# A change to a kernel

A Trainium2 kernel in Tile for eight cores. Each change is traced through the code before it is run; then its result is given, and at the end why.

## The inputs

From the reference program:

~~~python
kernel_name = 'mk_hybrid_d1_jaxref_r8_0cd0e3'
~~~

The reference program's inputs, by name, type and shape, before any split over the cores:

~~~text
L0_attn_a_x: bfloat16 [4, 512, 128]
L0_attn_a_proj_w: bfloat16 [2, 128, 512]
L0_attn_a_proj_b: bfloat16 [2, 512]
L0_attn_a_reto_w: bfloat16 [2, 128, 128]
L0_attn_a_reto_b: bfloat16 [2, 128]
L0_attn_a_ln1_g: bfloat16 [2, 128]
L0_attn_a_ln1_b: bfloat16 [2, 128]
L0_attn_a_ln2_g: bfloat16 [2, 128]
L0_attn_a_ln2_b: bfloat16 [2, 128]
L0_attn_a_ffn1_w: bfloat16 [2, 128, 512]
L0_attn_a_ffn1_b: bfloat16 [2, 512]
L0_attn_a_ffn2_w: bfloat16 [2, 512, 128]
L0_attn_a_ffn2_b: bfloat16 [2, 128]
L0_attn_a_lnf_g: bfloat16 [128]
L0_attn_a_lnf_b: bfloat16 [128]
L0_attn_b_Wq: bfloat16 [16, 128, 8]
L0_attn_b_Wk: bfloat16 [16, 128, 8]
L0_attn_b_Wv: bfloat16 [16, 128, 8]
L0_attn_b_Wo: bfloat16 [128, 128]
L0_attn_b_bo: bfloat16 [128]
L0_ffn_gate_w: bfloat16 [128, 8]
L0_ffn_w1: bfloat16 [8, 128, 512]
L0_ffn_w3: bfloat16 [8, 128, 512]
L0_ffn_w2: bfloat16 [8, 512, 128]
~~~

## The kernel

This version passes the check below.

~~~python
import numpy as np
import ml_dtypes
from concourse import mybir
import concourse.bass as bass
AF = mybir.ActivationFunctionType
ALU = mybir.AluOpType
AX = mybir.AxisListType
F32 = mybir.dt.float32
BF = mybir.dt.bfloat16
HF = mybir.dt.float16
NEG = -1e30
EPS = 1e-5
def input_shard_spec():
    return {"L0_attn_a_x": (("core_a", "core_b"), None, None)}
def _tables():
    gamma = np.float32(1.0) - np.float32(2.0) ** (-5.0 - np.arange(16, dtype=np.float32))
    g = np.repeat(gamma.astype(np.float64), 8)
    hd = np.arange(128)
    r = np.arange(128)
    var = ((hd[:, None] % 32) // 8 == np.arange(4)[None, :]).astype(np.float64)
    block = (hd[:, None] // 8 == hd[None, :] // 8).astype(np.float64)
    ident = np.eye(128)
    tri = (r[None, :] >= r[:, None]).astype(np.float64)
    onesexp = np.broadcast_to((np.arange(32)[None, :] // 8 == np.arange(4)[:, None]).astype(np.float64).reshape(1, 128), (128, 128))
    wvmask = np.broadcast_to(var.T.reshape(1, 512), (128, 512))
    cb = np.concatenate([ident, tri, block, onesexp, wvmask], axis=1)
    pb, pf = [], []
    for half in (0, 1):
        oA, pA, oB, pB = half, 1 - half, 3 - half, 2 + half
        fA, fB = float(half == 1), float(half == 0)
        pos = lambda c: c * 128 + r
        tq = np.stack([g[:, None] ** pos(c)[None, :] for c in (oA, oB)], 1).reshape(128, 256)
        tk = np.stack([g[:, None] ** -pos(c)[None, :].astype(float) for c in (oA, oB)], 1).reshape(128, 1, 256)
        tk = (tk * var[:, :, None]).reshape(128, 1024)
        tkn = np.stack([s * g[None, :] ** -pos(c)[:, None].astype(float) for c, s in ((oA, 1), (pA, 1), (oB, 1), (pB, fB))], 1).reshape(128, 512)
        sc = np.stack([np.full(128, fA), np.full(128, fB)], 1)
        pf.append(np.concatenate([tq, tk, tkn, var, sc], axis=1))
        causal_n = np.where(r[None, :] <= r[:, None], 0.0, NEG)
        causal_t = causal_n.T
        flA = np.full((128, 128), 0.0 if half == 1 else NEG)
        flB = np.full((128, 128), 0.0 if half == 0 else NEG)
        pb.append(np.concatenate([causal_n, flA, causal_n, flB, causal_t, flA, causal_t, flB, block * fA], axis=1))
    return (cb.astype(ml_dtypes.bfloat16), np.stack(pb).astype(ml_dtypes.bfloat16), np.stack(pf).astype(np.float32))
def kernel(tc, ins, outs):
    nc = tc.nc
    V, S, T, G, SP = nc.vector, nc.scalar, nc.tensor, nc.gpsimd, nc.sync
    out = outs[0]
    I = {k.replace("L0_attn_a_", "a_").replace("L0_attn_b_", "b_").replace("L0_ffn_", "f_"): v for k, v in ins.items()}
    cb_np, pb_np, pf_np = _tables()
    cb_d, pb_d, pf_d = nc.inline_tensor(cb_np, "cb"), nc.inline_tensor(pb_np, "pb"), nc.inline_tensor(pf_np, "pf")
    pid = nc.partition_id()
    half = pid % 2
    peer = (pid // 2) * 2 + (1 - half)
    groups = [list(range(8))]
    with (
        tc.sbuf_pool(name="const", bufs=1) as cp,
        tc.sbuf_pool(name="work", bufs=2) as wp,
        tc.psum_pool(name="pbig", bufs=3) as pbig,
        tc.psum_pool(name="psm", bufs=2) as psm,
    ):
        def big():
            return pbig.tile([128, 1024], F32, name="big", tag="big")
        def small():
            return psm.tile([128, 512], F32, name="sm", tag="sm")
        def smallb():
            return psm.tile([128, 512], BF, name="smb", tag="sm")
        def smallh():
            return psm.tile([128, 512], HF, name="smh", tag="sm")
        def load(shape, dt, src, name, eng=SP):
            t = cp.tile(shape, dt, name=name)
            eng.dma_start(out=t[:], in_=src)
            return t
        x0 = cp.tile([128, 4, 128], BF, name="x0")
        xd = I["a_x"][0]
        for s, off in enumerate((half, 1 - half, 3 - half, half + 2)):
            SP.dma_start(out=x0[:, s, :], in_=xd[bass.ds(off * 128, 128), :])
        cb = load(list(cb_np.shape), BF, cb_d[:, :], "cbt", S)
        vec = cp.tile([16, 128], BF, name="vec")
        for k, nm in enumerate(("a_ln1_g", "a_ln1_b", "a_ln2_g", "a_ln2_b")):
            S.dma_start(out=vec[2 * k:2 * k + 2, :], in_=I[nm][:, :])
        S.dma_start(out=vec[8:16, :], in_=I["a_proj_b"][:, :].rearrange("l (c d) -> (l c) d", c=4))
        pw = load([128, 2, 512], BF, I["a_proj_w"][:, :, :].rearrange("l d f -> d l f"), "pw")
        pf = load([128, pf_np.shape[2]], F32, pf_d[bass.ds(half, 1), :, :].rearrange("o p f -> p (o f)"), "pft")
        pb = load([128, pb_np.shape[2]], BF, pb_d[bass.ds(half, 1), :, :].rearrange("o p f -> p (o f)"), "pbt")
        brow = {}
        for nm, w in (("a_proj_b", 512), ("a_reto_b", 128), ("a_ffn1_b", 512), ("a_ffn2_b", 128)):
            t = cp.tile([1, 2, w], BF, name=nm + "row")
            SP.dma_start(out=t[:], in_=I[nm][:, :].unsqueeze(0))
            brow[nm] = t
        rw = load([128, 2, 128], BF, I["a_reto_w"][:, :, :].rearrange("l d f -> d l f"), "rw")
        f1 = load([128, 2, 512], BF, I["a_ffn1_w"][:, :, :].rearrange("l d f -> d l f"), "f1")
        f2 = load([128, 2, 4, 128], BF, I["a_ffn2_w"][:, :, :].rearrange("l (p c) d -> p l c d", c=4), "f2")
        lnf = cp.tile([128, 2, 128], BF, name="lnf")
        SP.dma_start(out=lnf[:, 0, :], in_=I["a_lnf_g"][:].unsqueeze(0).broadcast_to([128, 128]))
        SP.dma_start(out=lnf[:, 1, :], in_=I["a_lnf_b"][:].unsqueeze(0).broadcast_to([128, 128]))
        gwb = load([128, 8], BF, I["f_gate_w"][:, :], "gwb")
        w1 = load([128, 8, 512], BF, I["f_w1"][:, :, :].rearrange("e d f -> d e f"), "w1")
        w3 = load([128, 8, 512], BF, I["f_w3"][:, :, :].rearrange("e d f -> d e f"), "w3")
        w2 = load([128, 8, 4, 128], BF, I["f_w2"][:, :, :].rearrange("e (p c) d -> p e c d", c=4), "w2")
        wqkv = cp.tile([128, 3, 16, 8], BF, name="wqkv")
        for k, nm in enumerate(("b_Wq", "b_Wk", "b_Wv")):
            SP.dma_start(out=wqkv[:, k, :, :], in_=I[nm][:, :, :].rearrange("h d k -> d h k"))
        wo = load([128, 128], BF, I["b_Wo"][:, :], "wo")
        bo = load([1, 128], BF, I["b_bo"][:].unsqueeze(0), "bo")
        identb, tri, block = cb[:, 0:128], cb[:, 128:256], cb[:, 256:384]
        idh = cp.tile([128, 128], HF, name="idh")
        V.tensor_copy(idh[:], identb)
        ident = idh[:]
        onesexp = cb[:, 384:512].rearrange("p (i c) -> p i c", i=4)
        wvmask = cb[:, 512:1024].rearrange("p (i c) -> p i c", i=4)
        tq = pf[:, 0:256]
        tk = pf[:, 256:1280].rearrange("p (i n) -> p i n", i=4)
        tkn = pf[:, 1280:1792].rearrange("p (s c) -> p s c", s=4)
        hvar = pf[:, 1792:1796]
        fA, fB = pf[:, 1796:1797], pf[:, 1797:1798]
        mN = pb[:, 0:512].rearrange("p (t c) -> p t c", t=2)
        mT = pb[:, 512:1024].rearrange("p (t c) -> p t c", t=2)
        blockA = pb[:, 1024:1152]
        ones = cp.tile([1, 512], BF, name="ones")
        V.memset(ones[:], 1.0)
        vt = smallb()
        T.transpose(vt[:, 0:16], vec[:], identb[0:16, 0:16])
        vT = cp.tile([128, 16], F32, name="vT")
        V.tensor_copy(vT[:], vt[:, 0:16])
        hb = cp.tile([128, 2], F32, name="hb")
        V.tensor_scalar(hb[:], vT[:, 8:16].rearrange("p (l c) -> p l c", l=2)[:, :, 3], 0.5, None, ALU.mult)
        wvx = cp.tile([128, 3, 4, 128], BF, name="wvx")
        bvx = cp.tile([1, 2, 4, 128], BF, name="bvx")
        for l in range(2):
            V.tensor_tensor(wvx[:, l], pw[:, l, 256:384].unsqueeze(1).broadcast_to([128, 4, 128]), wvmask, ALU.mult)
            V.tensor_tensor(bvx[:, l], brow["a_proj_b"][:, l, 256:384].unsqueeze(1).broadcast_to([1, 4, 128]), wvmask[0:1], ALU.mult)
        mhalf = cp.tile([128, 4], F32, name="mhalf")
        V.memset(mhalf[:], -0.5)
        def rsqrt(o, v, n):
            ve = wp.tile([128, n], F32, name="ve%d" % n, tag="ve")
            V.tensor_scalar(ve[:], v, EPS, None, ALU.add)
            G.tensor_tensor(o, ve[:], mhalf[:, 0:n], ALU.pow)
        def ln_stats(x, n, tag):
            st = wp.tile([128, n, 6], F32, name="st" + tag, tag="st")
            mv = wp.tile([128, n, 2], F32, name="mv" + tag, tag="mv")
            for t in range(n):
                V.bn_stats(st[:, t, :], x[:, t, :])
            for t in range(n):
                V.bn_aggr(mv[:, t, :], st[:, t, :])
            rs = wp.tile([128, n], F32, name="rs" + tag, tag="rs")
            rsqrt(rs[:], mv[:, :, 1], n)
            return mv, rs
        def normalize(x, mv, rs, n, dt, tag):
            xh = wp.tile([128, n, 128], dt, name="xh" + tag, tag="xh" + str(dt))
            for t in range(n):
                V.tensor_scalar(xh[:, t, :], x[:, t, :], mv[:, t, 0:1], rs[:, t:t + 1], ALU.subtract, ALU.mult)
            return xh
        mv, rs = ln_stats(x0, 4, "0")
        xr = cp.tile([128, 2, 128], F32, name="xr")
        for t in range(2):
            V.tensor_scalar(xr[:, t, :], x0[:, 2 * t, :], mv[:, 2 * t, 0:1], rs[:, 2 * t:2 * t + 1], ALU.subtract, ALU.mult)
        vr = wp.tile([128, 4], F32, name="vr")
        V.tensor_tensor(vr[:], mv[:, :, 1], rs[:], ALU.mult)
        V.tensor_tensor(vr[:], vr[:], rs[:], ALU.mult)
        rsqrt(vr[:], vr[:], 4)
        V.tensor_tensor(vr[:], vr[:], rs[:], ALU.mult)
        xh = normalize(x0, mv, vr, 4, HF, "l0")
        ubuf = cp.tile([128, 2, 128], BF, name="ubuf")
        uall = cp.tile([128, 8, 256], BF, name="uall")
        for l in range(2):
            nt = 4 if l == 0 else 2
            if l == 1:
                mv, rs = ln_stats(xr, 2, "a1")
                xh = normalize(xr, mv, rs, 2, HF, "a1")
            pt = smallh()
            for t in range(nt):
                T.transpose(pt[:, t * 128:(t + 1) * 128], xh[:, t, :], ident)
            xT = wp.tile([128, nt, 128], HF, name="xT%d" % l)
            V.tensor_scalar(xT[:], pt[:, 0:nt * 128].rearrange("p (t n) -> p t n", t=nt), vT[:, l:l + 1], vT[:, 2 + l:3 + l], ALU.mult, ALU.add)
            own = [0, 2] if l == 0 else [0, 1]
            xo_ap = xT[:, 0::2, :] if l == 0 else xT[:]
            pbias = lambda c: vT[:, 8 + 4 * l + c:9 + 4 * l + c]
            qk = big()
            T.matmul(qk[:, 0:256], lhsT=pw[:, l, 0:128], rhs=xo_ap, start=True, stop=True)
            T.matmul(qk[:, 512:768], lhsT=pw[:, l, 128:256], rhs=xo_ap, start=True, stop=True)
            T.matmul(qk[:, 256:512], lhsT=pw[:, l, 384:512], rhs=xo_ap, start=True, stop=True)
            qT = wp.tile([128, 256], BF, name="qT")
            V.scalar_tensor_tensor(qT[:], qk[:, 0:256], pbias(0), tq, ALU.add, ALU.mult)
            kx = wp.tile([128, 4, 256], BF, name="kx")
            V.scalar_tensor_tensor(kx[:], qk[:, 512:768].unsqueeze(1).broadcast_to([128, 4, 256]), pbias(1), tk, ALU.add, ALU.mult)
            xob = wp.tile([128, 256], HF, name="xob")
            S.activation(xob[:], qk[:, 256:512], AF.Identity, bias=pbias(3))
            th = wp.tile([128, 256], HF, name="th")
            S.activation(th[:], qk[:, 256:512], AF.Tanh, bias=hb[:, l:l + 1], scale=0.5)
            gt = wp.tile([128, 256], HF, name="gt")
            V.scalar_tensor_tensor(gt[:], th[:], 1.0, xob[:], ALU.add, ALU.mult)
            kn = wp.tile([128, nt, 128], BF, name="kn%d" % l)
            vn = wp.tile([128, nt, 128], HF, name="vn%d" % l)
            for t in range(nt):
                if l == 0 and t == 2:
                    continue
                pk = small()
                T.matmul(pk[:, 0:256], lhsT=xT[:, t, :], rhs=pw[:, l, 128:384], start=True, stop=False)
                T.matmul(pk[:, 0:256], lhsT=ones[:, 0:128], rhs=brow["a_proj_b"][:, l, 128:384], start=False, stop=True)
                slot = t if l == 0 else 2 * t
                V.tensor_tensor(kn[:, t, :], pk[:, 0:128], tkn[:, slot, :], ALU.mult)
                S.copy(vn[:, t, :], pk[:, 128:256])
            vx = wp.tile([128, 2, 4, 128], HF, name="vx")
            for t in range(2):
                pv = small()
                T.matmul(pv[:], lhsT=xT[:, own[t], :], rhs=wvx[:, l], start=True, stop=False)
                T.matmul(pv[:], lhsT=ones[:, 0:128], rhs=bvx[:, l], start=False, stop=True)
                S.copy(vx[:, t], pv[:].rearrange("p (i c) -> p i c", i=4))
            sA = wp.tile([128, 128], BF, name="sA")
            sB = wp.tile([128, 128], BF, name="sB")
            if l == 0:
                pu = small()
                T.matmul(pu[:, 0:128], lhsT=kn[:, 1, :], rhs=vn[:, 1, :], start=True, stop=True)
                T.matmul(pu[:, 128:256], lhsT=kn[:, 0, :], rhs=vn[:, 0, :], start=True, stop=False)
                T.matmul(pu[:, 128:256], lhsT=kn[:, 1, :], rhs=vn[:, 1, :], start=False, stop=False)
                T.matmul(pu[:, 128:256], lhsT=kn[:, 3, :], rhs=vn[:, 3, :], start=False, stop=True)
                V.tensor_tensor(sA[:], pu[:, 0:128], blockA, ALU.mult)
                V.tensor_tensor(sB[:], pu[:, 128:256], block, ALU.mult)
            else:
                pu = small()
                for t in range(2):
                    T.matmul(pu[:, t * 128:(t + 1) * 128], lhsT=kn[:, t, :], rhs=vn[:, t, :], start=True, stop=True)
                V.tensor_tensor(ubuf[:], pu[:, 0:256].rearrange("p (t c) -> p t c", t=2), block.unsqueeze(1).broadcast_to([128, 2, 128]), ALU.mult)
                with tc.collective(replica_groups=groups, shared_outs=[uall[:]], sems=1, stream="u") as cc:
                    (recv,) = cc.sems
                    n = cc.remote_dma_broadcast_einops(uall[:], ubuf[:].rearrange("p t c -> p (t c)"), remote_sem=recv, repeat="R p f -> S p R f")
                    cc.wait_inc(recv, n, acquire=[uall[:]])
            scT = wp.tile([128, 2, 4, 4, 128], HF, name="scT")
            for t in range(2):
                for jp in range(2):
                    ps = big()
                    for i in range(4):
                        for jj in range(2):
                            j = 2 * jp + jj
                            T.matmul(ps[:, jj * 512 + i * 128: jj * 512 + (i + 1) * 128], lhsT=kx[32 * j:32 * j + 32, i, t * 128:(t + 1) * 128], rhs=qT[32 * j:32 * j + 32, t * 128:(t + 1) * 128], start=True, stop=True)
                    V.tensor_tensor(scT[:, t, 2 * jp:2 * jp + 2].rearrange("p j i n -> p (j i) n"), ps[:].rearrange("p (a n) -> p a n", n=128), tri.unsqueeze(1).broadcast_to([128, 8, 128]), ALU.mult)
            ret = small()
            for t in range(2):
                for i in range(4):
                    for j in range(4):
                        T.matmul(ret[32 * j:32 * j + 32, t * 128:(t + 1) * 128], lhsT=vx[:, t, i, 32 * j:32 * j + 32], rhs=scT[:, t, j, i, :], start=(t == 0 and i == 0), stop=False, skip_group_check=True, tile_position=(0, 32 * j))
            if l == 1:
                rB = wp.tile([128, 256], BF, name="rB")
                V.tensor_copy(rB[:], uall[:, bass.ds(peer, 1), :].rearrange("p o f -> p (o f)"))
                V.tensor_scalar(sA[:], rB[:, 0:128], fA, None, ALU.mult)
                V.tensor_tensor(sB[:], rB[:, 0:128], ubuf[:, 0, :], ALU.add)
                V.scalar_tensor_tensor(sB[:], rB[:, 128:256], fB, sB[:], ALU.mult, ALU.add)
            T.matmul(ret[:, 0:128], lhsT=sA[:], rhs=qT[:, 0:128], start=False, stop=True, skip_group_check=True)
            T.matmul(ret[:, 128:256], lhsT=sB[:], rhs=qT[:, 128:256], start=False, stop=True, skip_group_check=True)
            gd = wp.tile([128, 256], HF, name="gd")
            V.scalar_tensor_tensor(gd[:], ret[:, 0:256], 0.5, gt[:], ALU.mult, ALU.mult)
            po = small()
            for t in range(2):
                T.matmul(po[:, t * 128:(t + 1) * 128], lhsT=gd[:, t * 128:(t + 1) * 128], rhs=rw[:, l, :], start=True, stop=False)
                T.matmul(po[:, t * 128:(t + 1) * 128], lhsT=ones[:, 0:128], rhs=brow["a_reto_b"][:, l, :], start=False, stop=True)
            V.tensor_tensor(xr[:], po[:, 0:256].rearrange("p (t c) -> p t c", t=2), xr[:], ALU.add)
            mv, rs = ln_stats(xr, 2, "f%d" % l)
            xh2 = normalize(xr, mv, rs, 2, HF, "f%d" % l)
            pt = smallh()
            for t in range(2):
                T.transpose(pt[:, t * 128:(t + 1) * 128], xh2[:, t, :], ident)
            xT2 = wp.tile([128, 256], HF, name="xT2")
            V.tensor_scalar(xT2[:], pt[:, 0:256], vT[:, 4 + l:5 + l], vT[:, 6 + l:7 + l], ALU.mult, ALU.add)
            hh = wp.tile([128, 4, 256], HF, name="hh")
            f1v = f1[:, l, :].rearrange("p (q c) -> p c q", c=4)
            b1v = brow["a_ffn1_b"][:, l, :].rearrange("p (q c) -> p c q", c=4)
            ph = big()
            for c in range(4):
                T.matmul(ph[:, c * 256:(c + 1) * 256], lhsT=f1v[:, c, :], rhs=xT2[:], start=True, stop=False)
                T.matmul(ph[:, c * 256:(c + 1) * 256], lhsT=b1v[:, c, :], rhs=ones[:, 0:256], start=False, stop=True)
                if c % 2 == 1:
                    S.activation(hh[:, c - 1:c + 1, :], ph[:, (c - 1) * 256:(c + 1) * 256].rearrange("p (c n) -> p c n", c=2), AF.Gelu)
            pf2 = small()
            for t in range(2):
                for c in range(4):
                    T.matmul(pf2[:, t * 128:(t + 1) * 128], lhsT=hh[:, c, t * 128:(t + 1) * 128], rhs=f2[:, l, c, :], start=(c == 0), stop=False)
                T.matmul(pf2[:, t * 128:(t + 1) * 128], lhsT=ones[:, 0:128], rhs=brow["a_ffn2_b"][:, l, :], start=False, stop=True)
            V.tensor_tensor(xr[:], pf2[:, 0:256].rearrange("p (t c) -> p t c", t=2), xr[:], ALU.add)
        mv, rs = ln_stats(xr, 2, "lf")
        xhf = normalize(xr, mv, rs, 2, F32, "lf")
        x1 = cp.tile([128, 2, 128], F32, name="x1")
        V.tensor_tensor(xhf[:], xhf[:], lnf[:, 0:1, :].broadcast_to([128, 2, 128]), ALU.mult)
        V.tensor_tensor(xhf[:], xhf[:], lnf[:, 1:2, :].broadcast_to([128, 2, 128]), ALU.add)
        V.tensor_tensor(x1[:], xhf[:], x0[:, 0::2, :], ALU.add)
        def moe(x, odt, nm):
            mv, rs = ln_stats(x, 2, nm)
            xh = normalize(x, mv, rs, 2, HF, nm)
            pt = smallh()
            for t in range(2):
                T.transpose(pt[:, t * 128:(t + 1) * 128], xh[:, t, :], ident)
            xT = wp.tile([128, 256], HF, name="xTm")
            V.tensor_copy(xT[:], pt[:, 0:256])
            pl = small()
            for t in range(2):
                T.matmul(pl[:, t * 8:(t + 1) * 8], lhsT=xT[:, t * 128:(t + 1) * 128], rhs=gwb[:], start=True, stop=True)
            lg = wp.tile([128, 2, 8], F32, name="lg")
            V.tensor_copy(lg[:], pl[:, 0:16].rearrange("p (t e) -> p t e", t=2))
            mx = wp.tile([128, 2, 8], F32, name="mx")
            for t in range(2):
                V.max(out=mx[:, t, :], in_=lg[:, t, :])
            sm = wp.tile([128, 2], F32, name="smid")
            V.tensor_tensor(sm[:], mx[:, :, 0], mx[:, :, 1], ALU.add)
            df = wp.tile([128, 2, 8], F32, name="df")
            for t in range(2):
                V.tensor_scalar(df[:, t, :], lg[:, t, :], 2.0, sm[:, t:t + 1], ALU.mult, ALU.subtract)
            tg = wp.tile([128, 2, 8], F32, name="tg")
            S.activation(tg[:], df[:], AF.Tanh, scale=0.5)
            ge = wp.tile([128, 2, 8], F32, name="ge")
            for t in range(2):
                V.tensor_scalar(ge[:, t, :], lg[:, t, :], mx[:, t, 1:2], None, ALU.is_ge)
            gate = wp.tile([128, 2, 8], HF, name="gate")
            V.scalar_tensor_tensor(gate[:].rearrange("p t e -> p (t e)"), tg[:].rearrange("p t e -> p (t e)"), 1.0, ge[:].rearrange("p t e -> p (t e)"), ALU.add, ALU.mult)
            xg = wp.tile([128, 8, 256], HF, name="xg")
            acc = small()
            def gates(q):
                pg = big()
                for e4 in range(4):
                    e = 4 * q + e4
                    for t in range(2):
                        T.matmul(pg[:, e4 * 256 + t * 128: e4 * 256 + (t + 1) * 128], lhsT=gate[:, t, e:e + 1].broadcast_to([128, 128]), rhs=ident, start=True, stop=True)
                V.tensor_tensor(xg[:, 4 * q:4 * q + 4, :], pg[:].rearrange("p (e n) -> p e n", e=4), xT[:].unsqueeze(1).broadcast_to([128, 4, 256]), ALU.mult)
            def up(e, w, rhs):
                p = big()
                wv = w[:, e, :].rearrange("p (q c) -> p c q", c=4)
                for c in range(4):
                    T.matmul(p[:, c * 256:(c + 1) * 256], lhsT=wv[:, c, :], rhs=rhs, start=True, stop=True)
                return p
            sil = wp.tile([128, 8, 1024], HF, name="sil", bufs=1)
            hs = wp.tile([128, 8, 4, 256], HF, name="hs", bufs=1)
            def silu(e):
                a = up(e, w1, xT[:])
                S.activation(sil[:, e, :], a[:], AF.Silu)
            def down(e):
                for t in range(2):
                    for c in range(4):
                        T.matmul(acc[:, t * 128:(t + 1) * 128], lhsT=hs[:, e, c, t * 128:(t + 1) * 128], rhs=w2[:, e, c, :], start=(e == 0 and t == 0 and c == 0), stop=(e == 7 and c == 3), skip_group_check=True)
            silu(0)
            silu(1)
            gates(0)
            gates(1)
            for e in range(8):
                b = up(e, w3, xg[:, e, :])
                V.tensor_tensor(hs[:, e].rearrange("p c n -> p (c n)"), b[:], sil[:, e, :], ALU.mult)
                if e + 2 < 8:
                    silu(e + 2)
                if e > 0:
                    down(e - 1)
            down(7)
            xo = cp.tile([128, 2, 128], odt, name="xo" + nm)
            V.scalar_tensor_tensor(xo[:].rearrange("p t c -> p (t c)"), acc[:, 0:256], 0.5, x[:].rearrange("p t c -> p (t c)"), ALU.mult, ALU.add)
            return xo
        x2 = moe(x1, F32, "m0")
        V.tensor_tensor(wvx[:, 2], wqkv[:, 2].rearrange("p h k -> p (h k)").unsqueeze(1).broadcast_to([128, 4, 128]), wvmask, ALU.mult)
        pwo = smallb()
        T.transpose(pwo[:, 0:128], wo[:], identb)
        woT = cp.tile([128, 128], BF, name="woT")
        V.tensor_copy(woT[:], pwo[:, 0:128])
        mv, rs = ln_stats(x2, 2, "at")
        xh = normalize(x2, mv, rs, 2, HF, "at")
        pt = smallh()
        for t in range(2):
            T.transpose(pt[:, t * 128:(t + 1) * 128], xh[:, t, :], ident)
        xTo = cp.tile([128, 2, 128], HF, name="xTo")
        V.tensor_copy(xTo[:], pt[:, 0:256].rearrange("p (t n) -> p t n", t=2))
        xall = cp.tile([128, 8, 256], HF, name="xall")
        with tc.collective(replica_groups=groups, shared_outs=[xall[:]], sems=1, stream="x") as cc:
            (recv,) = cc.sems
            n = cc.remote_dma_broadcast_einops(xall[:], xTo[:].rearrange("p t n -> p (t n)"), remote_sem=recv, repeat="R p f -> S p R f")
            cc.wait_inc(recv, n, acquire=[xall[:]])
        xTp = cp.tile([128, 2, 128], HF, name="xTp")
        pq = small()
        T.matmul(pq[:, 0:256], lhsT=wqkv[:, 0].rearrange("p h k -> p (h k)"), rhs=xTo[:], start=True, stop=True)
        qT = cp.tile([128, 256], HF, name="qTb")
        S.copy(qT[:], pq[:, 0:256])
        kT = cp.tile([128, 4, 128], HF, name="kTb")
        kx = cp.tile([128, 4, 4, 128], HF, name="kxb")
        vx = cp.tile([128, 4, 4, 128], HF, name="vxb")
        def kv(src, o):
            pk = small()
            T.matmul(pk[:, 0:256], lhsT=wqkv[:, 1].rearrange("p h k -> p (h k)"), rhs=src[:], start=True, stop=True)
            S.copy(kT[:, o::2, :], pk[:, 0:256].rearrange("p (t n) -> p t n", t=2))
            for i in range(4):
                V.tensor_scalar(kx[:, i, o::2, :], kT[:, o::2, :], hvar[:, i:i + 1], None, ALU.mult)
            for t in range(2):
                pv = small()
                T.matmul(pv[:], lhsT=src[:, t, :], rhs=wvx[:, 2], start=True, stop=True)
                S.copy(vx[:, 2 * t + o], pv[:].rearrange("p (i c) -> p i c", i=4))
        kv(xTo, 0)
        V.tensor_copy(xTp[:].rearrange("p t n -> p (t n)"), xall[:, bass.ds(peer, 1), :].rearrange("p o f -> p (o f)"))
        kv(xTp, 1)
        nd = small()
        first = [True] * 4
        for t in range(2):
            nb = 2 if t == 0 else 4
            W = nb * 128
            tcols = slice(t * 128, (t + 1) * 128)
            for i in range(4):
                nmx = wp.tile([128, 4], BF, name="nmx", tag="nmx", bufs=3)
                for jp in range(2):
                    ps = big()
                    for jj in range(2):
                        j = 2 * jp + jj
                        T.matmul(ps[:, jj * 512:jj * 512 + W], lhsT=qT[32 * j:32 * j + 32, tcols], rhs=kx[32 * j:32 * j + 32, i, 0:nb, :], start=True, stop=False)
                    for jj in range(2):
                        T.matmul(ps[:, jj * 512 + W - 256:jj * 512 + W], lhsT=ident, rhs=mN[:, t, :], start=False, stop=True)
                    V.tensor_reduce(nmx[:, 2 * jp:2 * jp + 2], ps[:].rearrange("p (a n) -> p a n", a=2)[:, :, 0:W], AX.X, ALU.max, negate=True)
                pT = wp.tile([128, 4, 512], HF, name="pT", tag="pT", bufs=2)
                for jp in range(2):
                    ps = big()
                    for jj in range(2):
                        j = 2 * jp + jj
                        for b in range(nb):
                            T.matmul(ps[:, jj * 512 + b * 128:jj * 512 + (b + 1) * 128], lhsT=kx[32 * j:32 * j + 32, i, b, :], rhs=qT[32 * j:32 * j + 32, tcols], start=(b == 0), stop=False, skip_group_check=True)
                    for jj in range(2):
                        T.matmul(ps[:, jj * 512 + W - 256:jj * 512 + W], lhsT=ident, rhs=mT[:, t, :], start=False, stop=False, skip_group_check=True)
                        j = 2 * jp + jj
                        T.matmul(ps[:, jj * 512:jj * 512 + W], lhsT=nmx[:, j:j + 1].broadcast_to([128, 128]), rhs=ident.unsqueeze(1).broadcast_to([128, nb, 128]), start=False, stop=True, skip_group_check=True)
                    S.activation(pT[:, 2 * jp:2 * jp + 2, 0:W], ps[:].rearrange("p (a n) -> p a n", a=2)[:, :, 0:W], AF.Exp, scale=float(1.0 / np.sqrt(8.0)))
                for b in range(nb):
                    for j in range(4):
                        T.matmul(nd[32 * j:32 * j + 32, t * 128:(t + 1) * 128], lhsT=vx[:, b, i, 32 * j:32 * j + 32], rhs=pT[:, j, b * 128:(b + 1) * 128], start=first[j], stop=False, skip_group_check=True, tile_position=(0, 32 * j))
                        first[j] = False
                        T.matmul(nd[32 * j:32 * j + 32, 256 + t * 128:256 + (t + 1) * 128], lhsT=onesexp[:, i, :], rhs=pT[:, j, b * 128:(b + 1) * 128], start=False, stop=(t == 1 and i == 3 and b == nb - 1), skip_group_check=True, tile_position=(0, 32 * j))
        rc = wp.tile([128, 256], F32, name="rc")
        V.reciprocal(rc[:], nd[:, 256:512])
        ao = wp.tile([128, 256], HF, name="ao")
        V.tensor_tensor(ao[:], nd[:, 0:256], rc[:], ALU.mult)
        po = small()
        for t in range(2):
            T.matmul(po[:, t * 128:(t + 1) * 128], lhsT=ao[:, t * 128:(t + 1) * 128], rhs=woT[:], start=True, stop=False)
            T.matmul(po[:, t * 128:(t + 1) * 128], lhsT=ones[:, 0:128], rhs=bo[:], start=False, stop=True)
        x3 = cp.tile([128, 2, 128], F32, name="x3")
        V.tensor_tensor(x3[:], po[:, 0:256].rearrange("p (t c) -> p t c", t=2), x2[:], ALU.add)
        x4 = moe(x3, BF, "m1")
        oall = cp.tile([128, 8, 256], BF, name="oall")
        with tc.collective(replica_groups=groups, shared_outs=[oall[:]], sems=1, stream="o") as cc:
            (recv,) = cc.sems
            n = cc.remote_dma_broadcast_einops(oall[:], x4[:].rearrange("p t n -> p (t n)"), remote_sem=recv, repeat="R p f -> S p R f")
            cc.wait_inc(recv, n, acquire=[oall[:]])
        ov = oall[:].rearrange("p (b h) (t d) -> p b h t d", h=2, t=2)
        od = out[:, :, :].rearrange("b (c p) d -> p b c d", p=128)
        for h in range(2):
            SP.dma_start(out=od[:, :, h, :], in_=ov[:, :, h, 0, :])
            S.dma_start(out=od[:, :, 3 - h, :], in_=ov[:, :, h, 1, :])
~~~

## The check

Each version is built for the chip and then run in the instruction-level simulator with its race detector on. The run must end, and the outputs must be finite and agree with the reference within bounds. A version can fail by a data race, a semaphore race, a deadlock, NaN or inf, wrong values, a read of memory that it has not written, or a refusal by the build. The simulator fills memory that was never written with NaN and refuses most reads of bytes that still belong to an earlier tile. Tile gives a tile its slot at its first write; tiles of one tag take their slots in the order in which the code first writes them, while other ready work may be reordered; a deadlock over slots is found when the kernel is built.

## Change 1, to the kernel above

~~~diff
--- before.py
+++ after.py
@@ -34,12 +34,16 @@
         tk = (tk * var[:, :, None]).reshape(128, 1024)
         tkn = np.stack([s * g[None, :] ** -pos(c)[:, None].astype(float) for c, s in ((oA, 1), (pA, 1), (oB, 1), (pB, fB))], 1).reshape(128, 512)
         sc = np.stack([np.full(128, fA), np.full(128, fB)], 1)
-        pf.append(np.concatenate([tq, tk, tkn, var, sc], axis=1))
+        aug = np.zeros((128, 5))
+        aug[9::32, 0] = -60000.0
+        aug[10::32, 1] = -60000.0
+        aug[8::32, 2:5] = 1.0
+        aug[9::32, 3] = 60000.0 * (half == 0)
+        aug[10::32, 4] = 60000.0 * (half == 1)
+        pf.append(np.concatenate([tq, tk, tkn, aug, sc], axis=1))
         causal_n = np.where(r[None, :] <= r[:, None], 0.0, NEG)
         causal_t = causal_n.T
-        flA = np.full((128, 128), 0.0 if half == 1 else NEG)
-        flB = np.full((128, 128), 0.0 if half == 0 else NEG)
-        pb.append(np.concatenate([causal_n, flA, causal_n, flB, causal_t, flA, causal_t, flB, block * fA], axis=1))
+        pb.append(np.concatenate([causal_n, causal_t, block * fA], axis=1))
     return (cb.astype(ml_dtypes.bfloat16), np.stack(pb).astype(ml_dtypes.bfloat16), np.stack(pf).astype(np.float32))
 def kernel(tc, ins, outs):
     nc = tc.nc
@@ -111,11 +115,10 @@
         tq = pf[:, 0:256]
         tk = pf[:, 256:1280].rearrange("p (i n) -> p i n", i=4)
         tkn = pf[:, 1280:1792].rearrange("p (s c) -> p s c", s=4)
-        hvar = pf[:, 1792:1796]
-        fA, fB = pf[:, 1796:1797], pf[:, 1797:1798]
-        mN = pb[:, 0:512].rearrange("p (t c) -> p t c", t=2)
-        mT = pb[:, 512:1024].rearrange("p (t c) -> p t c", t=2)
-        blockA = pb[:, 1024:1152]
+        aug = lambda c: pf[:, 1792 + c:1793 + c]
+        fA, fB = pf[:, 1797:1798], pf[:, 1798:1799]
+        mN, mT = pb[:, 0:128], pb[:, 128:256]
+        blockA = pb[:, 256:384]
         ones = cp.tile([1, 512], BF, name="ones")
         V.memset(ones[:], 1.0)
         vt = smallb()
@@ -351,6 +354,11 @@
             return xo
         x2 = moe(x1, F32, "m0")
         V.tensor_tensor(wvx[:, 2], wqkv[:, 2].rearrange("p h k -> p (h k)").unsqueeze(1).broadcast_to([128, 4, 128]), wvmask, ALU.mult)
+        wx = cp.tile([128, 2, 4, 128], BF, name="wx")
+        G.memset(wx[:], 0.0)
+        for k in range(2):
+            for i in range(4):
+                G.tensor_copy(wx[:, k, i].rearrange("p (j c) -> p j c", j=4)[:, :, 0:8], wqkv[:, k].rearrange("p (j i) d -> p i j d", i=4)[:, i])
         pwo = smallb()
         T.transpose(pwo[:, 0:128], wo[:], identb)
         woT = cp.tile([128, 128], BF, name="woT")
@@ -368,59 +376,87 @@
             n = cc.remote_dma_broadcast_einops(xall[:], xTo[:].rearrange("p t n -> p (t n)"), remote_sem=recv, repeat="R p f -> S p R f")
             cc.wait_inc(recv, n, acquire=[xall[:]])
         xTp = cp.tile([128, 2, 128], HF, name="xTp")
-        pq = small()
-        T.matmul(pq[:, 0:256], lhsT=wqkv[:, 0].rearrange("p h k -> p (h k)"), rhs=xTo[:], start=True, stop=True)
-        qT = cp.tile([128, 256], HF, name="qTb")
-        S.copy(qT[:], pq[:, 0:256])
-        kT = cp.tile([128, 4, 128], HF, name="kTb")
+        qx = cp.tile([128, 4, 2, 128], HF, name="qx")
+        qx2 = cp.tile([128, 4, 2, 128], HF, name="qx2")
         kx = cp.tile([128, 4, 4, 128], HF, name="kxb")
         vx = cp.tile([128, 4, 4, 128], HF, name="vxb")
-        def kv(src, o):
-            pk = small()
-            T.matmul(pk[:, 0:256], lhsT=wqkv[:, 1].rearrange("p h k -> p (h k)"), rhs=src[:], start=True, stop=True)
-            S.copy(kT[:, o::2, :], pk[:, 0:256].rearrange("p (t n) -> p t n", t=2))
+        nmx = cp.tile([128, 8, 128], HF, name="nmx")
+        V.memset(nmx[:], 0.0)
+        def proj(w, src):
+            p = big()
             for i in range(4):
-                V.tensor_scalar(kx[:, i, o::2, :], kT[:, o::2, :], hvar[:, i:i + 1], None, ALU.mult)
+                T.matmul(p[:, i * 256:(i + 1) * 256], lhsT=wx[:, w, i], rhs=src[:], start=True, stop=True)
+            return p[:].rearrange("p (i t n) -> p i t n", i=4, t=2)
+        def vproj(src, o):
             for t in range(2):
                 pv = small()
                 T.matmul(pv[:], lhsT=src[:, t, :], rhs=wvx[:, 2], start=True, stop=True)
-                S.copy(vx[:, 2 * t + o], pv[:].rearrange("p (i c) -> p i c", i=4))
-        kv(xTo, 0)
+                V.tensor_copy(vx[:, 2 * t + o], pv[:].rearrange("p (i c) -> p i c", i=4))
+        p = proj(0, xTo)
+        for t in range(2):
+            V.tensor_scalar(qx[:, :, t, :], p[:, :, t, :], aug(t), None, ALU.add)
+        p = proj(1, xTo)
+        S.activation(kx[:, :, 0::2, :], p, AF.Identity, bias=aug(2))
+        vproj(xTo, 0)
         V.tensor_copy(xTp[:].rearrange("p t n -> p (t n)"), xall[:, bass.ds(peer, 1), :].rearrange("p o f -> p (o f)"))
-        kv(xTp, 1)
+        p = proj(1, xTp)
+        for t in range(2):
+            S.activation(kx[:, :, 2 * t + 1, :], p[:, :, t, :], AF.Identity, bias=aug(3 + t))
+        vproj(xTp, 1)
         nd = small()
         first = [True] * 4
-        for t in range(2):
-            nb = 2 if t == 0 else 4
+        grp = [(t, i) for t in range(2) for i in range(4)]
+        def pass1(g):
+            t, i = grp[g]
+            nb = 2 + 2 * t
             W = nb * 128
-            tcols = slice(t * 128, (t + 1) * 128)
-            for i in range(4):
-                nmx = wp.tile([128, 4], BF, name="nmx", tag="nmx", bufs=3)
-                for jp in range(2):
-                    ps = big()
-                    for jj in range(2):
-                        j = 2 * jp + jj
-                        T.matmul(ps[:, jj * 512:jj * 512 + W], lhsT=qT[32 * j:32 * j + 32, tcols], rhs=kx[32 * j:32 * j + 32, i, 0:nb, :], start=True, stop=False)
-                    for jj in range(2):
-                        T.matmul(ps[:, jj * 512 + W - 256:jj * 512 + W], lhsT=ident, rhs=mN[:, t, :], start=False, stop=True)
-                    V.tensor_reduce(nmx[:, 2 * jp:2 * jp + 2], ps[:].rearrange("p (a n) -> p a n", a=2)[:, :, 0:W], AX.X, ALU.max, negate=True)
-                pT = wp.tile([128, 4, 512], HF, name="pT", tag="pT", bufs=2)
-                for jp in range(2):
-                    ps = big()
-                    for jj in range(2):
-                        j = 2 * jp + jj
-                        for b in range(nb):
-                            T.matmul(ps[:, jj * 512 + b * 128:jj * 512 + (b + 1) * 128], lhsT=kx[32 * j:32 * j + 32, i, b, :], rhs=qT[32 * j:32 * j + 32, tcols], start=(b == 0), stop=False, skip_group_check=True)
-                    for jj in range(2):
-                        T.matmul(ps[:, jj * 512 + W - 256:jj * 512 + W], lhsT=ident, rhs=mT[:, t, :], start=False, stop=False, skip_group_check=True)
-                        j = 2 * jp + jj
-                        T.matmul(ps[:, jj * 512:jj * 512 + W], lhsT=nmx[:, j:j + 1].broadcast_to([128, 128]), rhs=ident.unsqueeze(1).broadcast_to([128, nb, 128]), start=False, stop=True, skip_group_check=True)
-                    S.activation(pT[:, 2 * jp:2 * jp + 2, 0:W], ps[:].rearrange("p (a n) -> p a n", a=2)[:, :, 0:W], AF.Exp, scale=float(1.0 / np.sqrt(8.0)))
+            per = 4 if t == 0 else 2
+            for jp in range(4 // per):
+                ps = big()
+                for jj in range(per):
+                    j = jp * per + jj
+                    T.matmul(ps[:, jj * W:(jj + 1) * W], lhsT=qx[32 * j:32 * j + 32, i, t, :], rhs=kx[32 * j:32 * j + 32, i, 0:nb, :], start=(jj * W % 512 == 0), stop=False, skip_group_check=True)
+                for jj in range(per):
+                    T.matmul(ps[:, (jj + 1) * W - 256:(jj + 1) * W - 128], lhsT=identb, rhs=mN, start=False, stop=True, skip_group_check=True)
+                j = jp * per
+                V.tensor_reduce(nmx[:, g, 32 * j + 8::32][:, 0:per], ps[:].rearrange("p (a n) -> p a n", n=W), AX.X, ALU.max, negate=True)
+        def pass2(g):
+            t, i = grp[g]
+            nb = 2 + 2 * t
+            W = nb * 128
+            per = 4 if t == 0 else 2
+            pq = small()
+            T.matmul(pq[:, 0:128], lhsT=wx[:, 0, i], rhs=xTo[:, t, :], start=True, stop=False)
+            T.matmul(pq[:, 0:128], lhsT=nmx[:, g, :], rhs=ident, start=False, stop=True)
+            S.activation(qx2[:, i, t, :], pq[:, 0:128], AF.Identity, bias=aug(t))
+            pT = wp.tile([128, 4, W], HF, name="pT%d" % t, tag="pT", bufs=3)
+            for jp in range(4 // per):
+                ps = big()
                 for b in range(nb):
-                    for j in range(4):
-                        T.matmul(nd[32 * j:32 * j + 32, t * 128:(t + 1) * 128], lhsT=vx[:, b, i, 32 * j:32 * j + 32], rhs=pT[:, j, b * 128:(b + 1) * 128], start=first[j], stop=False, skip_group_check=True, tile_position=(0, 32 * j))
-                        first[j] = False
-                        T.matmul(nd[32 * j:32 * j + 32, 256 + t * 128:256 + (t + 1) * 128], lhsT=onesexp[:, i, :], rhs=pT[:, j, b * 128:(b + 1) * 128], start=False, stop=(t == 1 and i == 3 and b == nb - 1), skip_group_check=True, tile_position=(0, 32 * j))
+                    for jj in range(per):
+                        j = jp * per + jj
+                        T.matmul(ps[:, jj * W + b * 128:jj * W + (b + 1) * 128], lhsT=kx[32 * j:32 * j + 32, i, b, :], rhs=qx2[32 * j:32 * j + 32, i, t, :], start=(b == 0 and jj * W % 512 == 0), stop=False, skip_group_check=True)
+                for jj in range(per):
+                    T.matmul(ps[:, (jj + 1) * W - 256:(jj + 1) * W - 128], lhsT=identb, rhs=mT, start=False, stop=True, skip_group_check=True)
+                S.activation(pT[:, jp * per:(jp + 1) * per], ps[:].rearrange("p (a n) -> p a n", n=W), AF.Exp, scale=float(1.0 / np.sqrt(8.0)))
+            return pT
+        def av(g, pT):
+            t, i = grp[g]
+            nb = 2 + 2 * t
+            for b in range(nb):
+                for j in range(4):
+                    T.matmul(nd[32 * j:32 * j + 32, t * 128:(t + 1) * 128], lhsT=vx[:, b, i, 32 * j:32 * j + 32], rhs=pT[:, j, b * 128:(b + 1) * 128], start=first[j], stop=False, skip_group_check=True, tile_position=(0, 32 * j))
+                    first[j] = False
+                for j in range(4):
+                    T.matmul(nd[32 * j:32 * j + 32, 256 + t * 128:256 + (t + 1) * 128], lhsT=onesexp[:, i, :], rhs=pT[:, j, b * 128:(b + 1) * 128], start=False, stop=(t == 1 and i == 3 and b == nb - 1), skip_group_check=True, tile_position=(0, 32 * j))
+        pTs = {}
+        for g in range(10):
+            if g < 8:
+                pass1(g)
+            if 1 <= g <= 8:
+                pTs[g - 1] = pass2(g - 1)
+            if g >= 2:
+                av(g - 2, pTs[g - 2])
         rc = wp.tile([128, 256], F32, name="rc")
         V.reciprocal(rc[:], nd[:, 256:512])
         ao = wp.tile([128, 256], HF, name="ao")
~~~

### Trace

1. The diff, hunk by hunk.
   - Tables: `pf` replaces the 4 `var` columns with 5 `aug` columns. `pb` drops the `flA`/`flB` blocks and shrinks to 384 columns.
   - Views: `aug(c)` is column 1792+c, `fA`/`fB` are columns 1797/1798, and `mN`, `mT`, `blockA` are re-sliced.
   - `wx` [128,2,4,128] BF: GpSimd memset plus 8 copies from `wqkv`.
   - Projections: `qx`, `kx` and `vx`, through `proj` (tag `big`) and `vproj` (tag `sm`); `qx2` and `nmx` are allocated here.
   - Attention: `pass1`, `pass2` and `av` pipelined over 8 groups. For t=0, one `big` tile of two banks holds four heads instead of two.
   - Tag `pT` goes from 2 to 3 buffers.

2. Table offsets. 256+1024+512 = 1792, `aug` takes 1792..1796, and `sc` takes 1797 and 1798, which matches `fA, fB = pf[:, 1797:1798], pf[:, 1798:1799]`. `pb` is causal_n 0:128, causal_t 128:256, block 256:384, and the views match. This closes.

3. `wx`. `"p (j i) d -> p i j d"` with i=4 takes head h=4j+i, and the copy puts its 8 dims at columns 32j..32j+7. The old `var` selected h%4==i in quadrant j, so the head set is the same. Columns 32j+8..31 come from `G.memset(wx[:], 0.0)`. The copies overlap the memset's bytes, so Tile tracks that dependency. All operands are in SBUF, so GpSimd is legal.

4. Does the arithmetic mask replace `flA`/`flB`?
   - For t=0, `qx` has -60000 at rows 9, 41, 73, 105. Slot 1 of `kx` gets `aug(3)`, which is 60000 at those rows when half==0.
   - For t=1, row 10 of each quadrant pairs with `aug(4)` on slot 3 when half==1.
   - The old masks were NEG for slot 1 when half==0 and for slot 3 when half==1, so they agree.
   - Cross terms: t=1 queries have row 9 equal to 0, so slot 1 is not masked for them.
   - 60000 is exact in fp16 (1875·32). The product, -3.6e9, is in fp32 PSUM and is finite. Exp gives 0.

5. The maximum. `nmx[:, g, 32 * j + 8::32][:, 0:per]` is columns 8, 40, 72, 104 for t=0, and 8, 40 then 72, 104 for t=1. The other columns come from the memset to 0. `T.matmul(pq[:, 0:128], lhsT=nmx[:, g, :], rhs=ident, ...)` places -max at rows 32j+8. `kx` has 1.0 there through `aug(2)` and `aug(3 + t)`, since `aug[8::32, 2:5] = 1.0`. The subtraction is therefore correct. The -max shift is common to a query's keys and cancels in num/den.

6. Causal block position. With t=0, W=256, `(jj + 1) * W - 256` is 0, 256, 512, 768, which is slot 0 of each head. With t=1, W=512, it is 256 and 768, which is slot 2. Both are the own blocks. Every column of `ps` is written (4·256 or 2·512), so the reduce and the Exp read no unwritten word.

7. Flags. For t=0 in `pass1`, `start=(jj * W % 512 == 0)` is true for jj=0 and 2. By the Trainium skill's PSUM page, first_mm clears the bits of the whole bank, so jj=1 finds clear bits and overwrites. That holds if jj=0 comes first, as written. Numerically this closes.

8. Which array rows feed one bank? In `pass1` at g=0 (t=0, i=0):
   - jj=0: `lhsT=qx[0:32, 0, 0, :]`, output `ps[:, 0:256]`, bank 0, row tile 0.
   - jj=1: `qx[32:64, ...]`, output `ps[:, 256:512]`, bank 0, row tile 32.
   - jj=2: row tile 64, bank 1. jj=3: row tile 96, bank 1.

   K is 32 and the start partitions differ, so these are distinct row tiles. All write partitions 0..127 of the bank. The removed code used `jj * 512`, so each row tile had a bank of its own even when W was 256. The `scT` loop does the same.

9. Does anything order jj=0 against jj=1? Both are on TensorE, write disjoint columns and read different partitions, and no other engine's instruction lies between them. The Trainium skill's PSUM page says different row tiles cannot access one PSUM bank at the same time, that software must synchronize them, and that two such writes into one bank × quadrant raise the collision. The TensorE page says matmuls of different row groups run concurrently, with starts about 4 ns apart. Queue order of completion is therefore no protection. Tile gives two TensorE instructions queue order only, and its bank safety excludes exactly two row tiles in one bank. No semaphore separates them, and the K=128 mask matmul with `identb` comes only after all four. The suspicion does not close.

10. `pass2` for t=0 repeats it. At b=0, jj=0 writes columns 0:128 and jj=1 writes 256:384, both in bank 0, from row tiles 0 and 32. At b=1 they write 128:256 and 384:512. The groups are g=0..3. For t=1, jj=0 and jj=1 are in banks 0 and 1, so g=4..7 are free of it.

11. Remaining TensorE sites. `av` uses K=128 with column tiles at 32j, which write disjoint partitions, and its first write of each column tile has `first[j]` true. `proj` uses K=128 with single-matmul groups, so two `start=True` in one bank lose nothing. The two `pq` matmuls are K=128 as well.

12. Slots. `sm` has 2: after `nd`'s first write in `av(0)`, `nd` holds one slot and the `pq` tiles pass through the other, each freed by its activation. `big` has 3, each freed by its reduce or Exp. `pT` has 3: at g=2, pT(1) is written before `av(0)` releases pT(0), so two are live. The last trips, g=8 (`pass2(7)`, `av(6)`) and g=9 (`av(7)`), create no cycle.

13. Space. `wx`, `qx`, `qx2` and `nmx` add 2 KiB each and `pT` 4 KiB. `kT`, `qT` and the smaller `pb` return about 3 KiB. The total comes to roughly 195 to 200 KiB of about 208, so it fits. Dtype mixes (BF `wx` with HF `xTo`) do not involve fp32. The PSUM reads are by ScalarE and VectorE only.

14. Weighing. Masks, maxima, flags, slots and reads of unwritten memory close. One fault remains: neighbouring row tiles write the same PSUM bank in the four t=0 groups, met first in `pass1(0)` at jj=0 and jj=1, with nothing to keep them apart. The issue order is fixed as a back-to-back pair, so the overlap is likely. The forecast is a PSUM bank conflict reported as a race. What remains uncertain is whether the checker tracks row tiles on a single engine; if not, the values would come out right.

Verdict before the run: it fails with a data race (chance of passing: 35 in 100).

### Result

The version failed with a data race.

~~~text
concourse.bass_interp.WorkerRaceCondition: Worker process crashed during simulation: 2 (exit code 1), 3 (exit code 1), 4 (exit code 1), 6 (exit code 1), 7 (exit code 1), 8 (exit code 1)
Worker 2 raised bass_rust.PsumBankConflict: PSUM bank conflict (core 1): PE WRITE(big_912) and the earlier PE WRITE(big_912) both use PSUM bank 4, partitions 0-31, and nothing orders them: the earlier instruction is PE instruction #770 and engine PE is only synchronized with PE instructions through #764. PSUM collision: two Tensor Engine matmuls from different row tiles (stationary operands at SBUF partitions 0 and 32, tiling mode 32x128) write the same PSUM bank quadrant (partitions 0-127 and 0-127) without ordering. The PE array runs different row tiles of one tiling mode concurrently; on tr [cut]
Prior Instruction I-913 :  PE Matmult wait:S[Activation_88]>=28 out=[dt.float32@big_912_set:[[1024, 128], [1, 256]]] in=[dt.float16@kxb_874_set:[[2048, 32], [1, 256]], dt.float16@qx_872_set:[[1024, 32], [1, 128]]] start_tensor_calc=True stop_tensor_calc=False tile_size=(32, 128) tile_position=(0, 0) ldweights=False  layer=timed_kernel
Current Instruction I-914 :  PE Matmult out=[dt.float32@big_912_set+256:[[1024, 128], [1, 256]]] in=[dt.float16@kxb_874_set+65536:[[2048, 32], [1, 256]], dt.float16@qx_872_set+32768:[[1024, 32], [1, 128]]] start_tensor_calc=False stop_tensor_calc=False tile_size=(32, 128) tile_position=(32, 0) ldweights=False  layer=timed_kernel
Prior Instruction Traceback:
File "kernel.py", line 455, in kernel
pass1(g)
File "kernel.py", line 418, in pass1
T.matmul(ps[:, jj * W:(jj + 1) * W], lhsT=qx[32 * j:32 * j + 32, i, t, :], rhs=kx[32 * j:32 * j + 32, i, 0:nb, :], start=(jj * W % 512 == 0), stop=False, skip_group_check=True)
~~~

## Trying a fix

Steps 8 to 10 found it: I-913 and I-914 are `pass1(0)` at `jj=0` and `jj=1`, tile positions (0, 0) and (32, 0), outputs +0 and +256, both in PSUM bank 4. Each head of a pair needs its own 512-column bank, in `pass2` also.

~~~diff
--- before.py
+++ after.py
@@ -411,19 +411,19 @@
             nb = 2 + 2 * t
             W = nb * 128
-            per = 4 if t == 0 else 2
+            per = 2
             for jp in range(4 // per):
                 ps = big()
                 for jj in range(per):
                     j = jp * per + jj
-                    T.matmul(ps[:, jj * W:(jj + 1) * W], lhsT=qx[32 * j:32 * j + 32, i, t, :], rhs=kx[32 * j:32 * j + 32, i, 0:nb, :], start=(jj * W % 512 == 0), stop=False, skip_group_check=True)
+                    T.matmul(ps[:, jj * 512:jj * 512 + W], lhsT=qx[32 * j:32 * j + 32, i, t, :], rhs=kx[32 * j:32 * j + 32, i, 0:nb, :], start=True, stop=False, skip_group_check=True)
                 for jj in range(per):
-                    T.matmul(ps[:, (jj + 1) * W - 256:(jj + 1) * W - 128], lhsT=identb, rhs=mN, start=False, stop=True, skip_group_check=True)
+                    T.matmul(ps[:, jj * 512 + W - 256:jj * 512 + W - 128], lhsT=identb, rhs=mN, start=False, stop=True, skip_group_check=True)
                 j = jp * per
-                V.tensor_reduce(nmx[:, g, 32 * j + 8::32][:, 0:per], ps[:].rearrange("p (a n) -> p a n", n=W), AX.X, ALU.max, negate=True)
+                V.tensor_reduce(nmx[:, g, 32 * j + 8::32][:, 0:per], ps[:].rearrange("p (a n) -> p a n", a=2)[:, :, 0:W], AX.X, ALU.max, negate=True)
         def pass2(g):
             t, i = grp[g]
             nb = 2 + 2 * t
             W = nb * 128
-            per = 4 if t == 0 else 2
+            per = 2
             pq = small()
             T.matmul(pq[:, 0:128], lhsT=wx[:, 0, i], rhs=xTo[:, t, :], start=True, stop=False)
@@ -436,8 +436,8 @@
                     for jj in range(per):
                         j = jp * per + jj
-                        T.matmul(ps[:, jj * W + b * 128:jj * W + (b + 1) * 128], lhsT=kx[32 * j:32 * j + 32, i, b, :], rhs=qx2[32 * j:32 * j + 32, i, t, :], start=(b == 0 and jj * W % 512 == 0), stop=False, skip_group_check=True)
+                        T.matmul(ps[:, jj * 512 + b * 128:jj * 512 + (b + 1) * 128], lhsT=kx[32 * j:32 * j + 32, i, b, :], rhs=qx2[32 * j:32 * j + 32, i, t, :], start=(b == 0), stop=False, skip_group_check=True)
                 for jj in range(per):
-                    T.matmul(ps[:, (jj + 1) * W - 256:(jj + 1) * W - 128], lhsT=identb, rhs=mT, start=False, stop=True, skip_group_check=True)
-                S.activation(pT[:, jp * per:(jp + 1) * per], ps[:].rearrange("p (a n) -> p a n", n=W), AF.Exp, scale=float(1.0 / np.sqrt(8.0)))
+                    T.matmul(ps[:, jj * 512 + W - 256:jj * 512 + W - 128], lhsT=identb, rhs=mT, start=False, stop=True, skip_group_check=True)
+                S.activation(pT[:, jp * per:(jp + 1) * per], ps[:].rearrange("p (a n) -> p a n", a=2)[:, :, 0:W], AF.Exp, scale=float(1.0 / np.sqrt(8.0)))
             return pT
         def av(g, pT):
~~~

Each score tile now holds two heads in separate banks, so row tiles 0 and 32, or 64 and 96, never share one. For `t=0` only columns 0:256 and 512:768 are written, and the reduce and the `Exp` read just those. `big` still has 3 slots, each freed by its own reader, and SBUF is unchanged. The run stopped before `pass2`, so a hidden fault in the folded maximum or its accuracy remains possible but unlikely. Chance of passing: 88 in 100.

The patched version passed the check.

The run confirms that the patch cures the fault and the values still agree; the patched version was not run on a chip. The `t=0` groups give up four heads in one `big` tile: each pass takes two tiles and two reduces or `Exp` calls. The `pass2` pair was mended with `pass1`; no run tested either half alone, and the failing run never reported the `pass2` pair.

## Why change 1 failed

The deciding rule is in the PSUM page of the Trainium skill, and the message repeats it: different row tiles may not write one bank at once unless something orders them. Tile gives two TensorE instructions queue order only. Before the change, `jj * 512` protected these lines by giving each head of a pair its own bank. On a chip the packed pair would be harmed: the page measured error 1004 at four or more fp32 columns, and these write 256.

The trace in hindsight. The forecast of the trace was right, by the true cause. Steps 8 and 9 decided it: they named the two row tiles and found no wait between them. The first result settles step 14's doubt whether the checker tracks row tiles on a single engine: it does.

Step 10's `pass2` pair has the same layout, but the failing run stopped before reaching it. The patched version has neither pair.

Step 13's space total, "roughly 195 to 200 KiB", is given without a sum; the simulation ran, so the build accepted the space. The pass of the patched version also bears out the mask of step 4 and the folded maximum of step 5; of these the patch changed only the view that the reduce reads and the number of heads per reduce.

To carry over. When a change packs matmuls with K below 128 more tightly into PSUM, list for each bank the stationary operands' start partitions: two different row tiles of one tiling mode in one bank and quadrant need a real ordering, which TensorE queue order and disjoint columns do not give.
